# A change to a kernel

A Trainium2 kernel in Tile. Each change is traced through the code before it is run; then its result is given, and at the end why.

## The inputs

From the reference program:

~~~python
kernel_name = 'mk_xattn_ffn_d4_seqx_r8_2e6fd9'
~~~

The reference program's inputs, by name, type and shape:

~~~text
x: float32 [16, 128, 128]
ctx_1024: float32 [16, 128, 128]
mask_BxS2_bk0: bool [16, 128]
L0_xattn_wq: float32 [128, 128]
L0_xattn_bq: float32 [128]
L0_xattn_wk: float32 [128, 128]
L0_xattn_bk: float32 [128]
L0_xattn_wv: float32 [128, 128]
L0_xattn_bv: float32 [128]
L0_xattn_wo: float32 [128, 128]
L0_xattn_bo: float32 [128]
L0_ffn_w_r1: float32 [128, 32]
L0_ffn_b_r1: float32 [32]
L0_ffn_w_r2: float32 [32, 8]
L0_ffn_b_r2: float32 [8]
L0_ffn_w_h1: float32 [128, 32]
L0_ffn_b_h1: float32 [32]
L0_ffn_w_h2: float32 [32, 1]
L0_ffn_b_h2: float32 [1]
L0_ffn_expert_w1: float32 [8, 256, 64]
L0_ffn_expert_b1: float32 [8, 64]
L0_ffn_expert_w2: float32 [8, 64, 384]
L0_ffn_expert_b2: float32 [8, 384]
L0_ffn_w_s1: float32 [256, 64]
L0_ffn_b_s1: float32 [64]
L0_ffn_w_s2: float32 [64, 384]
L0_ffn_b_s2: float32 [384]
L0_ffn_shared_weight: float32 []
L0_ffn_w_f1: float32 [128, 256]
L0_ffn_b_f1: float32 [256]
L0_ffn_w_f2: float32 [256, 128]
L0_ffn_b_f2: float32 [128]
L0_ffn_integration_weight: float32 [128]
L0_ffn_mu: float32 [128]
L1_xattn_Wq: float32 [128, 128]
L1_xattn_bq: float32 [128]
L1_xattn_Wk: float32 [128, 128]
L1_xattn_bk: float32 [128]
L1_xattn_Wv: float32 [128, 128]
L1_xattn_bv: float32 [128]
L1_xattn_Wo: float32 [128, 128]
L1_xattn_bo: float32 [128]
L1_xattn_w1: float32 [64, 3]
L1_xattn_b1: float32 [64]
L1_xattn_w2: float32 [64, 64]
L1_xattn_b2: float32 [64]
L1_xattn_w3: float32 [1, 64]
L1_xattn_b3: float32 [1]
L1_ffn_router_w: float32 [128, 14]
L1_ffn_w1: float32 [14, 128, 256]
L1_ffn_b1: float32 [14, 256]
L1_ffn_w2: float32 [14, 256, 128]
L1_ffn_b2: float32 [14, 128]
L2_xattn_Wq1: float32 [128, 128]
L2_xattn_Wk1: float32 [128, 128]
L2_xattn_Wv1: float32 [128, 128]
L2_xattn_Wq2: float32 [128, 128]
L2_xattn_Wk2: float32 [128, 128]
L2_xattn_Wv2: float32 [128, 128]
L2_xattn_fc1_w: float32 [128, 128]
L2_xattn_fc1_b: float32 [128]
L2_xattn_fc2_w: float32 [128, 128]
L2_xattn_fc2_b: float32 [128]
L2_xattn_ln1_g: float32 [128]
L2_xattn_ln1_b: float32 [128]
L2_xattn_ln2_g: float32 [128]
L2_xattn_ln2_b: float32 [128]
L2_xattn_ln3_g: float32 [128]
L2_xattn_ln3_b: float32 [128]
L2_ffn_w_q: float32 [2048, 128]
L2_ffn_keys: float32 [8, 32, 2, 128]
L2_ffn_expert_down: float32 [1024, 128]
L2_ffn_expert_up: float32 [1024, 128]
L2_ffn_norm_w: float32 [128]
L3_xattn_Wq: float32 [128, 128]
L3_xattn_Wk: float32 [128, 128]
L3_xattn_Wv: float32 [128, 128]
L3_xattn_Wo: float32 [128, 128]
L3_xattn_bo: float32 [128]
L3_ffn_weight: float32 [128, 128]
L3_ffn_gate_w: float32 [8, 128]
L3_ffn_lora_U: float32 [8, 16, 128]
L3_ffn_lora_V: float32 [8, 128, 16]
~~~

## The kernel

This version passes the check below. Parts that the changes do not touch are left out, as marked.

~~~python
import math
from contextlib import ExitStack, nullcontext
import numpy as np
import concourse.bass as bass
import concourse.tile as tile
from concourse import mybir
from concourse._compat import with_exitstack
F32 = mybir.dt.float32
BF16 = mybir.dt.bfloat16
U8 = mybir.dt.uint8
U32 = mybir.dt.uint32
I32 = mybir.dt.int32
AF = mybir.ActivationFunctionType
ALU = mybir.AluOpType
AX = mybir.AxisListType
P = 128
NB = 16
GB = 4
NG = NB // GB
GT = GB * P
BIG = 1.0e30
ST = NB // 2
TILES = ST + 13
EW = 514
def _column(b):
    return np.reshape(b, (P, 1))
def _row(v):
    return np.broadcast_to(np.reshape(v, (1, -1)), (P, np.size(v)))
def _tall(a):
    return np.concatenate([a, np.zeros((P - a.shape[0], a.shape[1]), np.float32)])
def _packs(i):
# ... lines 32 to 122 left out
    packs["f2"] = [
# ... lines 124 to 128 left out
        ("sel", -np.concatenate([
            np.repeat(np.eye(32), 32, 1), np.tile(np.eye(32), (1, 32)), np.zeros((64, 1024)),
# ... lines 131 to 146 left out
        at, place = 0, {}
# ... lines 148 to 157 left out
def build(ctx: ExitStack, tc: tile.TileContext, x, ctxt, mask, packs, cols, out):
    nc = tc.nc
    PS = bass.MemoryType.PSUM
    const = ctx.enter_context(tc.tile_pool(name="const", bufs=1))
    weights = ctx.enter_context(tc.tile_pool(name="weights", bufs=1))
    dram = ctx.enter_context(tc.tile_pool(name="dram", bufs=1, space=bass.MemoryType.DRAM))
    small = ctx.enter_context(tc.tile_pool(name="small", bufs=4))
    psm = ctx.enter_context(tc.tile_pool(name="psm", bufs=2, space=PS))
    pss = ctx.enter_context(tc.tile_pool(name="pss", bufs=3, space=PS))
    X = const.tile([P, NB, P], F32, name="X")
    sb = {}
    widest = {k: max(packs[name].shape[1] for name in packs if name[0] == k) for k in "af"}
    def load(name):
        n = packs[name].shape[1]
        if name == "c":
            t = const.tile([P, n], F32, name="consts")
        else:
            t = weights.tile([P, widest[name[0]]], F32, name=f"weights_{name[0]}")
        nc.sync.dma_start(t[:, :n], packs[name])
        for key, (n, c, w) in cols[name].items():
            sb[f"{name}.{key}"] = t[:n, c : c + w]
    load("c")
    mask_sb = const.tile([P, NB * P], U8, name="mask_sb")
    mk = const.tile([P, NB], U8, name="mk")
    for n in range(NG):
        gb = slice(n * GB, (n + 1) * GB)
        nc.scalar.dma_start(X[:, gb, :], x.rearrange("b s d -> s b d")[:, gb, :])
        if n == 0:
            nc.scalar.dma_start(mask_sb, mask.rearrange("b s -> (b s)").partition_broadcast(P))
# ... lines 187 to 189 left out
    identb = const.tile([P, P], BF16, name="identb")
    nc.vector.tensor_copy(identb, ident)
    minus_half = const.tile([P, GB], F32, name="minus_half")
    nc.gpsimd.memset(minus_half, -0.5)
    def ps1(name):
        return psm.tile([P, 512], F32, tag="m", name=name)
    def ps2(name):
        return pss.tile([P, 2, 512], F32, tag="s", name=name)
    def mm(o, lhsT, rhs, start=True, stop=True):
        return nc.tensor.matmul(o, lhsT=lhsT, rhs=rhs, start=start, stop=stop)
    def rsqrt(o, v, eps, factor=None):
        w = v.shape[-1]
        ve = small.tile([P, w], F32, tag="rs_v")
        if factor is None:
            nc.vector.tensor_scalar_add(ve, v, eps)
        else:
            nc.vector.tensor_scalar(ve, v, factor, eps, ALU.mult, ALU.add)
        nc.gpsimd.tensor_tensor(o, ve, minus_half[:, :w], ALU.pow)
    def moments(xin, eps=1e-5, factor=None):
        st = small.tile([P, GB, 6], F32, tag="ln_st")
        mv = small.tile([P, GB, 2], F32, tag="ln_mv")
        for b in range(GB):
            nc.vector.bn_stats(st[:, b, :], xin[:, b, :])
            nc.vector.bn_aggr(mv[:, b, :], st[:, b, :])
        rstd = small.tile([P, GB], F32, tag="ln_rstd")
        rsqrt(rstd, mv[:, :, 1], eps, factor)
        return mv, rstd
    def layernorm(o, xin, eps=1e-5, factor=None):
        mv, rstd = moments(xin, eps, factor)
        for b in range(GB):
            last = nc.vector.tensor_scalar(
                o[:, b, :], xin[:, b, :], mv[:, b, 0:1], rstd[:, b : b + 1], ALU.subtract, ALU.mult
            )
        return last
    def transposed(o, xin, copy=None):
        pt = ps1("pt")
        for b in range(GB):
            nc.tensor.transpose(pt[:, b * P : (b + 1) * P], xin[:, b, :], ident)
        (copy or nc.scalar.copy)(o, pt)
    ctxT = const.tile([P, NB * P], F32, name="ctxT")
    arrivals = ExitStack()
    ctx_pool = arrivals.enter_context(tc.tile_pool(name="ctx", bufs=1, side="right"))
    ctx_sb = []
    for n in range(NG):
        t = ctx_pool.tile([P, GB, P], F32, name=f"ctx_sb{n}")
# ... lines 235 to 238 left out
    def grp(n):
        return slice(n * GB, (n + 1) * GB), slice(n * GT, (n + 1) * GT)
    nmss = []
    for j in range(2):
        nm = const.tile([P, 4, 4, 32], BF16, name=f"nms{j}")
        nc.gpsimd.memset(nm, 0.0)
        nmss.append(nm)
    parts = const.tile([P, 4, P], BF16, name="parts")
    ones = const.tile([P, P], BF16, name="ones")
    nc.gpsimd.memset(ones, 1.0)
    for b in range(GB):
        nc.vector.tensor_scalar_mul(parts[:, b], ones, sb["c.parts"][:, b : b + 1])
    issue = mybir.DependencyInfo(mybir.DependencyClass.NoSync, mybir.DependencyReason.DATA)
    def heads_attention(pk, scale, keep=None, cmask=None, cmaskT=None, warm=False, arrive=None,
                        finished=None, between=None):
        w = {k: sb[f"{pk}.{k}"] for k in cols[pk]}
        before = 6
        ahead = 11 if warm else 5
        alive = (ahead + 3) // GB + 1
        spread = before + 1 if warm else 3
        chain = []
        with tc.tile_pool(name=f"at_{pk}", bufs=2) as wk:
            if "qb" in w:
                qb = wk.tile([P, 1], F32, name="qb_s", bufs=1)
                nc.vector.tensor_scalar_mul(qb, w["qb"], scale)
            Vs = []
            for j in range(2):
                v = wk.tile([P, GB, 4, 160], F32, name=f"V{j}", bufs=1)
                nc.gpsimd.memset(v.rearrange("p b r x -> p (b r x)"), 0.0)
                Vs.append(v)
            group = {}
            def mmo(*args, **kw):
                ins = mm(*args, **kw).ins
                if chain:
                    tc.add_manual_dep(ins, chain[-1].name, issue, reason="order")
                chain.append(ins)
            def begin_norm(n):
                if arrive:
                    arrive(n, group[n - 1]["last"].ins if n else None)
                gb, _ = grp(n)
                xn = wk.tile([P, GB, P], F32, name="xn", bufs=1)
                with tc.issue_after(group[n - 1]["last"].ins) if n else nullcontext():
                    last = layernorm(xn, X[:, gb, :])
                nc.gpsimd.tensor_add(
                    X[:, gb, :], X[:, gb, :], w["bo"].unsqueeze(1).to_broadcast([P, GB, P])
                )
                group[n] = {"xn": xn, "nm": wk.tile([P, GB, 16], F32, name="nm", bufs=alive)}
                pk = ps1("pk")
                mm(pk, w["wk"], ctxT[:, grp(n)[1]])
                K = wk.tile([P, GT], F32, name="K", bufs=alive)
                with nullcontext() if n else tc.issue_after(last.ins):
                    if keep is not None:
                        nc.vector.scalar_tensor_tensor(
                            K, pk, w["kb"], mask_sb[:, grp(n)[1]], ALU.add, ALU.mult
# ... lines 293 to 297 left out
                    Kb = wk.tile([P, 4, GT], F32, name="Kb", bufs=1)
# ... lines 299 to 301 left out
            def begin_turn(n):
                xT = wk.tile([P, GT], F32, name="xT", bufs=1)
                transposed(xT, group[n]["xn"])
                group[n]["xT"] = xT
            def begin_queries(n):
# ... lines 307 to 309 left out
                Q = wk.tile([P, GT], F32, name="Q")
# ... lines 311 to 315 left out
                if warm:
                    for k, t in (("sq", Q), ("sk", d["K"])):
                        d[k] = wk.tile([P, GB], F32, name=f"t_{k}", bufs=alive)
# ... lines 319 to 321 left out
            def begin_blocks(n):
                Qb = wk.tile([P, 4, GT], F32, name="Qb", bufs=(spread + 3) // GB + 1)
                for g in range(4):
                    nc.scalar.activation(
                        Qb[:, g, :], group[n]["Q"], AF.Identity, scale=sb["c.gmask"][:, g : g + 1]
                    )
                group[n]["Qb"] = Qb
            def begin_values(n):
                V = Vs[n % 2]
# ... lines 331 to 344 left out
                group[n]["oT"] = wk.tile([P, GT], F32, name="oT")
# ... lines 346 to 369 left out
            def split(n, nm):
# ... lines 371 to 373 left out
                rest = wk.tile([P, GB, 4, 4], F32, name="rest", bufs=1)
# ... lines 375 to 382 left out
            def turn(n):
                pm = psm.tile([P, 1024], BF16, tag="m", name="pm")
                for g in range(4):
                    nc.tensor.transpose(
                        pm[:, g * P : (g + 1) * P],
                        nmss[n % 2][:, g].rearrange("p r j -> p (r j)"), identb,
                    )
                rows = wk.tile([P, 4, P], BF16, name="rows")
                nc.scalar.copy(rows.rearrange("p g q -> p (g q)"), pm[:, :512])
                group[n]["rows"] = rows
# ... lines 393 to 408 left out
            def over_keys(o, left, pTs):
                for g in range(4):
                    for r in range(4):
                        mmo(o[32 * r : 32 * r + 32], left(r, g),
                            pTs[r // 2][:, r % 2, g * P : (g + 1) * P], start=g == 0, stop=g == 3)
            def block_of_ones(r, g):
                return sb["c.sums"][:, 32 * g : 32 * g + 32]
            def inverse(s):
                y = wk.tile([P, P], F32, name="inv")
                nc.vector.reciprocal(y, s)
                return y
            def squared(i):
                Es = []
                for st in shifted(i):
                    E = wk.tile([P, 2, 512], F32, name="pT", bufs=6)
                    nc.scalar.activation(E, st, AF.Exp, scale=8.0**-0.5)
                    E2 = wk.tile([P, 2, 512], F32, name="E2", bufs=2)
                    nc.gpsimd.tensor_mul(E2, E, E)
                    Es.append((E, E2))
                return zip(*Es)
            def measured(i, Es, E2s):
                n, b = divmod(i, GB)
                if b == 0:
                    group[n]["var"] = wk.tile([P, GB], F32, name="t_var")
# ... lines 433 to 441 left out
            def apply_temperatures(n):
# ... lines 443 to 448 left out
                F = wk.tile([P, 3, 16, GB], F32, name="t_F", bufs=1)
# ... lines 450 to 458 left out
                h1 = wk.tile([64, 64], F32, name="t_h1", bufs=1)
# ... lines 460 to 462 left out
                h2 = wk.tile([64, 64], F32, name="t_h2", bufs=1)
# ... lines 464 to 466 left out
                c = wk.tile([P, 16, GB], F32, name="t_c", bufs=1)
# ... lines 468 to 473 left out
                own = wk.tile([P, 16, GB], F32, name="t_own", bufs=1)
                nc.vector.tensor_mul(own, c, hm)
                c2 = small.tile([P, GB], F32, tag="t_c2")
# ... lines 477 to 480 left out
            def exponents(i):
                pTs = []
                for st in shifted(i):
                    pT = wk.tile([P, 2, 512], F32, name="pT", bufs=6 if warm else 4)
                    if keep is not None:
                        nc.scalar.activation(pT, st, AF.Exp, bias=keep[1][:, i : i + 1])
                    else:
                        nc.scalar.activation(pT, st, AF.Exp)
                    pTs.append(pT)
                return pTs
            def weighted(i, pTs):
                n, b = divmod(i, GB)
                V, oT = Vs[n % 2], group[n]["oT"]
                av = ps1("av").rearrange("p (k q) -> p k q", k=4)
                over_keys(av[:, 0], lambda r, g: V[:, b, r, 32 * g : 32 * g + 32], pTs)
                over_keys(av[:, 1], block_of_ones, pTs)
                nc.vector.tensor_mul(oT[:, b * P : (b + 1) * P], av[:, 0], inverse(av[:, 1]))
                if warm and b == GB - 1:
                    lo = wk.tile([P, GT], F32, name="xT", bufs=1)
                    nc.vector.tensor_scalar_min(lo, oT, 0.0)
                    nc.vector.scalar_tensor_tensor(oT, oT, 0.0, lo, ALU.max, ALU.add)
            def finish(n):
                gb, _ = grp(n)
                oT = group.pop(n)["oT"]
                po = ps1("po")
                for b in range(GB):
                    mm(po[:, b * P : (b + 1) * P], oT[:, b * P : (b + 1) * P], w["wo"])
                nc.vector.tensor_add(X[:, gb, :], X[:, gb, :], po.rearrange("p (b d) -> p b d", b=GB))
            def due(at, of=GB):
                n, b = divmod(at, of)
                return n if b == 0 and 0 <= n < NG else None
# ... lines 512 to 542 left out
    def layer0_attention():
        w = {k: sb[f"a0.{k}"] for k in cols["a0"]}
        with tc.tile_pool(name="mask", bufs=1) as pool:
            pen = pool.tile([P, NB * P], BF16, name="pen")
            out = pool.tile([P, NB], F32, name="keys_out")
            def arrive(n, last):
                gt = grp(n)[1]
                transposed(ctxT[:, gt], ctx_sb[n])
                nc.scalar.activation(
                    pen[:, gt], mask_sb[:, gt], AF.Identity, bias=w["pen"][:, 1:2],
                    scale=w["pen"][:, 0:1],
                )
                if n == 1:
                    with tc.issue_after(last):
                        nc.vector.tensor_scalar(out, mk, 1.0e5, -1.0e5, ALU.mult, ALU.add)
            heads_attention("a0", 8.0**-0.5, keep=(pen, out), arrive=arrive)
        arrivals.close()
    def layer0_ffn():
        w = {k: sb[f"f0.{k}"] for k in cols["f0"]}
        HT = GT // 2
        with tc.tile_pool(name="f0w", bufs=2) as wk:
            sw = wk.tile([P, 2], F32, name="sw", bufs=1)
# ... lines 565 to 567 left out
            half = wk.tile([P, 2], F32, name="half", bufs=1)
            nc.vector.tensor_scalar_mul(half[:, 0:1], w["iw"], 0.5)
            nc.vector.tensor_scalar_mul(half[:, 1:2], w["b_h2"], 0.5)
            mid = wk.tile([P, 1], F32, name="mid", bufs=1)
            nc.gpsimd.memset(mid, 0.5)
            selm = wk.tile([P, 4 * P], BF16, name="selm", bufs=1)
            nc.vector.tensor_copy(selm, w["selm"])
            eb2 = wk.tile([P, 384], BF16, name="eb2", bufs=1)
# ... lines 576 to 582 left out
            for j in range(2):
                Ts.append(wk.tile([P, 2, GB, 4, 32], F32, name=f"T{j}", bufs=1))
                nc.gpsimd.memset(Ts[j].rearrange("p k b t e -> p (k b t e)"), 0.0)
                T32s.append(wk.tile([P, 2, GT], F32, name=f"T32{j}", bufs=1))
                T16s.append(wk.tile([P, 2, GT], BF16, name=f"T16{j}", bufs=1))
                hss.append(wk.tile([P, HT], F32, name=f"hs{j}", bufs=1))
                hhs.append(wk.tile([P, HT], F32, name=f"hh{j}", bufs=1))
# ... lines 590 to 592 left out
                Ws.append(wk.tile([P, 3, GT], F32, name=f"W{j}", bufs=1))
                nc.vector.tensor_copy(Ws[j][:, 2, :], sw[:, 0:1].to_broadcast([P, GT]))
            group = {}
            def routing(n):
                gb, _ = grp(n)
                xn = wk.tile([P, GB, P], F32, name="xn", bufs=1)
                layernorm(xn, X[:, gb, :])
                yield
                I = wk.tile([P, GT], F32, name="I0")
# ... lines 602 to 605 left out
                hr = wk.tile([32, GT], F32, name="hr", bufs=1)
# ... lines 607 to 611 left out
                L = wk.tile([P, GB, 8], F32, name="L")
# ... lines 613 to 618 left out
                gt = wk.tile(sh, F32, name="gt", bufs=1)
                eq = wk.tile(sh, F32, name="eq", bufs=1)
# ... lines 621 to 627 left out
                rank = wk.tile([P, GB, 8], F32, name="rank")
                nc.vector.tensor_reduce(rank, gt, AX.X, ALU.add)
                top = wk.tile([P, GB], F32, name="top")
                nc.vector.tensor_reduce(top, L, AX.X, ALU.max)
                E = wk.tile([P, GB, 8], F32, name="E")
                nc.vector.tensor_sub(E, L, top.unsqueeze(2).to_broadcast([P, GB, 8]))
                nc.scalar.activation(E, E, AF.Exp)
                T = Ts[n % 2]
# ... lines 636 to 641 left out
                own = wk.tile([P, GB, 8], F32, name="own")
                nc.vector.tensor_add(own, T[:, 0, :, 3, :8], T[:, 1, :, 3, :8])
                den = wk.tile([P, GB], F32, name="den")
# ... lines 645 to 661 left out
                M = wk.tile([P, 2, 4, GT], BF16, name="M")
# ... lines 663 to 675 left out
            def step(j, I, v, T16, M, W):
# ... lines 677 to 682 left out
                hm = wk.tile([P, 2, 4, HT], F32, name="hm")
                for c in range(0, 4, 2):
# ... lines 685 to 690 left out
                    he = wk.tile([P, 2, HT], F32, name="he")
# ... lines 692 to 697 left out
                def control(part):
                    ds_ = slice(part * P, (part + 1) * P)
                    pc = ps2("pc").rearrange("p r (k t) -> p (r k) t", k=2)
                    mm(pc[:, 2, :], w["ws2"][:, ds_], hs)
                    for c in range(4):
                        at = c * 384 + part * P
                        mm(pc[:, :2, :], w["ew2"][:, at : at + P], hm[:, :, c, :], start=c == 0,
                           stop=False)
                    mm(pc[:, :2, :], eb2[:, ds_], T16, start=False)
                    return pc[:, :3, :]
                def three(name):
                    return wk.tile([P, 3, HT], F32, name=name)
                def thrice(t):
                    return t.unsqueeze(1).to_broadcast([P, 3, HT])
                err = wk.tile([P, HT], F32, name="err")
# ... lines 713 to 730 left out
                vn = wk.tile([P, HT], F32, name="vn", bufs=4)
# ... lines 732 to 736 left out
                u = wk.tile([P, HT], F32, name="u")
                nc.vector.tensor_add(u, g[:, 0, :], g[:, 1, :])
                nc.vector.tensor_add(u, u, g[:, 2, :])
                xn = wk.tile([P, HT], F32, name="xnext")
# ... lines 741 to 745 left out
                hf = wk.tile([P, 2, HT], F32, name="hf")
# ... lines 747 to 754 left out
                halt = wk.tile([P, HT], F32, name="halt")
# ... lines 756 to 759 left out
                refined = wk.tile([P, HT], F32, name="refined")
# ... lines 761 to 764 left out
                In = wk.tile([P, HT], F32, name="In", bufs=4)
# ... lines 766 to 798 left out
    tables = [
        {k: dram.tile([TILES * P, P], F32, name=f"{k}{j}") for k in ("rows", "outs")}
        for j in range(2)
    ]
    zero = const.tile([P, P], F32, name="zero")
    nc.gpsimd.memset(zero, 0.0)
    def clear_tables():
        for d in tables:
            nc.sync.dma_start(
                d["rows"].rearrange("(t p) d -> p t d", p=P),
                zero.unsqueeze(1).to_broadcast([P, TILES, P]),
            )
    def layer1_ffn(wk):
        w = {k: sb[f"f1.{k}"] for k in cols["f1"]}
        earlier = wk.tile([P, P], BF16, name="earlier", bufs=1)
        nc.vector.tensor_copy(earlier, w["earlier"])
        state = []
        for j in range(2):
            d = dict(tables[j])
            d["xn"] = wk.tile([P, ST, P], F32, name="xn", bufs=1)
            d["H"] = wk.tile([P, ST, 14], BF16, name="H")
            d["S"] = wk.tile([P, ST + 1, 14], BF16, name="S")
            nc.vector.memset(d["S"][:, 0, :], 0.0)
            d["prob"] = wk.tile([P, ST], F32, name="prob")
            state.append(d)
        def routing(n):
# ... lines 825 to 830 left out
            xT = wk.tile([P, GT], F32, name="xT", bufs=1)
# ... lines 832 to 837 left out
            L = wk.tile(sh, F32, name="L")
            nc.vector.tensor_copy(L, pl.rearrange("p (b e) -> p b e", b=GB))
            top = small.tile([P, GB], F32, tag="top")
            nc.vector.tensor_reduce(top, L, AX.X, ALU.max)
            nc.vector.tensor_sub(L, L, top.unsqueeze(2).to_broadcast(sh))
            lead = wk.tile(sh, F32, name="lead")
            nc.vector.tensor_single_scalar(lead, L, 0.0, ALU.is_equal)
            nc.vector.tensor_mul(lead, lead, w["at"].unsqueeze(1).to_broadcast(sh))
            first = small.tile([P, GB], F32, tag="first")
# ... lines 847 to 854 left out
        def places(k):
            d = state[k]
            H, S = d["H"], d["S"]
            N = ST * 14
# ... lines 859 to 862 left out
            full = wk.tile([P, 14, ST], F32, name="full", bufs=1)
# ... lines 864 to 867 left out
            count = small.tile([P, 14], F32, tag="count")
            nc.vector.tensor_reduce(count, full, AX.X, ALU.add)
            below = wk.tile([P, 14, 14], F32, name="below", bufs=1)
# ... lines 871 to 874 left out
            at = small.tile([P, 14], F32, tag="at")
            nc.vector.tensor_reduce(at, below, AX.X, ALU.add)
            sh = [P, ST, 14]
            row = wk.tile(sh, F32, name="row", bufs=1)
# ... lines 879 to 883 left out
            pos = wk.tile([P, ST], F32, name="pos")
            nc.vector.tensor_reduce(pos, row, AX.X, ALU.add)
            place = wk.tile([P, ST], U32, name="place")
# ... lines 887 to 898 left out
            upto = wk.tile([1, TILES, 14], F32, name="upto", bufs=1)
# ... lines 900 to 903 left out
            ex = wk.tile([1, TILES], F32, name="ex")
            nc.vector.tensor_reduce(ex, upto, AX.X, ALU.add)
            where = wk.tile([1, TILES], I32, name="where")
# ... lines 907 to 909 left out
        def biases(k):
            d = state[k]
            H = d["H"]
            for m in range(2):
# ... lines 914 to 917 left out
                HT = wk.tile([P, GT], F32, name="xT", bufs=1)[:14]
# ... lines 919 to 925 left out
        def add(i, p, y):
            nc.vector.scalar_tensor_tensor(X[:, i, :], y, p, X[:, i, :], ALU.mult, ALU.add)
        def tiles(k):
# ... lines 929 to 933 left out
            for t in range(0, TILES, 3):
                of = wk.tile([P, 3, P], F32, name="of", bufs=3)
# ... lines 936 to 942 left out
                for r in range(3):
                    wt = wk.tile([P, EW], F32, name="wt", bufs=3)
# ... lines 945 to 949 left out
                rT = wk.tile([P, 3 * P], F32, name="rT", bufs=3)
                nc.scalar.copy(rT, pt[:, : 3 * P])
                ph = ps2("ph").rearrange("p u (c x) -> p (u c) x", c=2)
                hs = [wk.tile([P, 2, P], F32, name="h", bufs=4) for _ in range(3)]
# ... lines 954 to 967 left out
                y = wk.tile([P, 3 * P], F32, name="rT", bufs=3)
# ... lines 969 to 971 left out
        def back(k):
            d = state[k]
            gs = [wk.tile([P, GB, P], F32, name="g", bufs=2) for _ in range(2)]
# ... lines 975 to 985 left out
    def layer2_attention(wk):
        w = {k: sb[f"a2.{k}"] for k in cols["a2"]}
        scale = 8.0**-0.5
        sh = [P, GB, P]
        causal_mask = wk.tile(sh, BF16, name="causal_mask", bufs=1)
        nc.vector.tensor_copy(causal_mask, sb["c.causal"].unsqueeze(1).to_broadcast(sh))
        causal_mask = causal_mask.rearrange("p b k -> p (b k)")
        nought = wk.tile([P, 1], BF16, name="nought", bufs=1)
        nc.vector.memset(nought, 0.0)
        shift = wk.tile([P, 1], F32, name="shift", bufs=1)
# ... lines 996 to 999 left out
        A = wk.tile([P, 2, P], F32, name="A", bufs=1)
        nc.scalar.copy(A.rearrange("p k d -> p (k d)"), pw[:, : 2 * P])
        def tokens(tag, bufs):
            return wk.tile(sh, F32, name=tag, bufs=bufs)
        def features(tag, bufs):
            return wk.tile([P, GT], F32, name=tag, bufs=bufs)
        def projected(o, pp, weight, right):
            mm(pp, weight, right)
            nc.scalar.copy(o, pp)
            return o
        def values(o, pp, left, weight):
            for b in range(GB):
                bs = slice(b * P, (b + 1) * P)
                mm(pp[:, bs], left[:, bs], weight)
            nc.scalar.copy(o, pp)
            return o
        def summed(left, right, more):
            pz = ps1("pz")
            for b in range(GB):
                bs = slice(b * P, (b + 1) * P)
                mm(pz[:, bs], left[:, bs], right(bs), stop=False)
                nc.tensor.matmul(
                    pz[:, bs], lhsT=more[:, bs], rhs=ident, start=False, stop=True, is_transpose=True
                )
            return pz.rearrange("p (b d) -> p b d", b=GB)
        def weights(qT, kT, causal):
            pe = ps2("pe")
            e, few = pe[:, 0, :], pe[:, 1, : 2 * GB]
            for b in range(GB):
                mm(few[:, b : b + 1], kT[:, b * P : (b + 1) * P], qT[:, b * P : b * P + 1])
            yield
            mm(e, identb, causal_mask if causal else nought.to_broadcast([P, GT]), stop=False)
            for b in range(GB):
                bs = slice(b * P, (b + 1) * P)
                mm(e[:, bs], qT[:, bs], kT[:, bs], start=False, stop=False)
            seen = small.tile([P, GB], BF16, tag="seen")
# ... lines 1036 to 1039 left out
            gone = small.tile([P, GB], BF16, tag="gone")
            nc.vector.tensor_scalar(gone, few[:, GB:], w["key"], -BIG, ALU.is_le, ALU.mult)
            yield
            for b in range(GB):
# ... lines 1044 to 1047 left out
            top = small.tile([P, GB], F32, tag="top")
            nc.vector.tensor_reduce(top, e.rearrange("p (b k) -> p b k", b=GB), AX.X, ALU.max)
            nc.vector.tensor_scalar(top, top, -0.1 * BIG, -scale, ALU.max, ALU.mult)
            yield
            E = tokens("E", 3)
            total = small.tile([P, GB], F32, tag="total")
            for b in range(GB):
                nc.scalar.activation(
                    E[:, b, :], e[:, b * P : (b + 1) * P], AF.Exp, bias=top[:, b : b + 1], scale=scale,
                    accum_out=total[:, b : b + 1],
                )
            yield
            nc.vector.reciprocal(total, total)
            for b in range(GB):
                nc.scalar.mul(E[:, b, :], E[:, b, :], total[:, b : b + 1])
            yield
            return E
        def turned(E):
            pT = features("T", 9)
            transposed(pT, E)
            return pT
        def centred(r):
            mv, rstd = moments(r)
            yield
            low = small.tile([P, GB], F32, tag="low")
            nc.vector.scalar_tensor_tensor(low, mv[:, :, 0], -1.0, rstd, ALU.mult, ALU.mult)
            x = tokens("x", 4)
            for b in range(GB):
                nc.scalar.activation(
                    x[:, b, :], r[:, b, :], AF.Identity, bias=low[:, b : b + 1],
                    scale=rstd[:, b : b + 1],
                )
            return x
        def normed(x, *kinds):
            pt = ps1("pt")
            for b in range(GB):
                nc.tensor.transpose(pt[:, b * P : (b + 1) * P], x[:, b, :], ident)
            outs = []
            for gain, b in kinds:
                xT = features("T", 9)
                nc.scalar.activation(xT, pt, AF.Identity, bias=b, scale=gain)
                outs.append(xT)
            return outs
        context = {}
        def prepare(n):
            cT = ctxT[:, grp(n)[1]]
            k2 = projected(features("k2", 4), ps1("pk2"), A[:, 1, :], cT)
            yield
            context[n] = k2, values(features("v2", 4), ps1("pv2"), cT, w["Wv2"])
            yield
        def chain(n):
            gb, _ = grp(n)
            mv, rstd = moments(X[:, gb, :])
            yield
            x = tokens("x", 4)
            for b in range(GB):
                nc.vector.tensor_scalar(
                    x[:, b, :], X[:, n * GB + b, :], mv[:, b, 0:1], rstd[:, b : b + 1],
                    ALU.subtract, ALU.mult,
                )
            nc.gpsimd.tensor_add(X[:, gb, :], X[:, gb, :], w["ln3_b"].unsqueeze(1).to_broadcast(sh))
            yield
            xT = features("T", 9)
            transposed(xT, x)
            yield
            q = projected(features("q", 2), ps1("pq"), A[:, 0, :], xT)
            yield
            v = values(features("v", 2), ps1("pv"), xT, w["Wv1"])
            E = yield from weights(q, xT, True)
            pT = turned(E)
            yield
            r = summed(pT, lambda bs: v[:, bs], xT)
            yield
            x = yield from centred(r)
            yield
            xT, = normed(x, (w["ln1_gT"], w["ln1_bT"]))
            yield
            k2, v2 = context[n]
            E = yield from weights(xT, k2, False)
            pT = turned(E)
            yield
            r = summed(pT, lambda bs: v2[:, bs], xT)
            yield
            x = yield from centred(r)
            yield
            xT, more = normed(x, (w["ln2_gT"], w["ln2_bT"]), (w["ln2_gT"], shift))
            yield
            pp = ps1("pp")
            mm(pp, w["fc1_w"], xT)
            h = features("T", 9)
            nc.scalar.activation(h, pp, AF.Relu, bias=w["fc1_bT"])
            yield
            r = summed(h, lambda bs: w["fc2_w"], more)
            yield
            mv, rstd = moments(r)
            for b in range(GB):
                nc.vector.scalar_tensor_tensor(
                    r[:, b, :], r[:, b, :], mv[:, b, 0:1], w["ln3_g"], ALU.subtract, ALU.mult
                )
            yield
            for b in range(GB):
                at = X[:, n * GB + b, :]
                nc.vector.scalar_tensor_tensor(
                    at, r[:, b, :], rstd[:, b : b + 1], at, ALU.mult, ALU.add
                )
            yield
        return prepare, chain
    def layer2_ffn(wk):
        w = {k: sb[f"f2.{k}"] for k in cols["f2"]}
        none = wk.tile([P, 512], BF16, name="none", bufs=1)
        nc.gpsimd.memset(none, 0.0)
        whole = wk.tile([P, P], F32, name="whole", bufs=1)
        nc.gpsimd.memset(whole, 0.0)
        pk = ps1("pk")
        for c in range(16):
            mm(pk[:, c * 32 : (c + 1) * 32], w["w_q"][:, c * P : (c + 1) * P],
               w["keys"][:, c * 32 : (c + 1) * 32])
        keys = wk.tile([P, 512], F32, name="keys", bufs=1)
        nc.vector.tensor_copy(keys, pk)
        nc.vector.tensor_reduce(
            whole[:, :64], keys.rearrange("p (h k) -> p k h", h=8), AX.X, ALU.add
        )
        group = {}
        def begin(n):
            gb, _ = grp(n)
            xn = wk.tile([P, GB, P], F32, name="xn", bufs=1)
            layernorm(xn, X[:, gb, :], 1e-6 * 1e-5, 1.0 + 1e-6)
            xT = wk.tile([P, GT], F32, name="xT")
            transposed(xT, xn, lambda o, i: nc.scalar.mul(o, i, w["norm_w"]))
            pt = ps1("pt")
            mm(pt, whole, xT)
            tT = wk.tile([P, GT], F32, name="tT")
            nc.scalar.copy(tT, pt)
            group[n] = xT, tT
        def gelus(i):
            n, b = divmod(i, GB)
            pg = ps2("pg")
            for c in range(8):
                mm(pg[:, c // 4, c % 4 * P : (c % 4 + 1) * P], w["down"][:, c * P : (c + 1) * P],
                   group[n][0][:, b * P : (b + 1) * P])
            G = wk.tile([P, 8, P], F32, name="G")
            nc.scalar.activation(G, pg.rearrange("p r (c t) -> p (r c) t", c=4), AF.Gelu)
            return G
        def similar(i):
            n, b = divmod(i, GB)
            psim = ps1("psim")
            mm(psim, group[n][0][:, b * P : (b + 1) * P], keys)
            sim = wk.tile([P, 8, 2, 32], F32, name="sim", bufs=3)
            nc.scalar.copy(sim.rearrange("p h s k -> p (h s k)"), psim)
            return sim
        def thresholds(sim):
            best = wk.tile([P, 8, 2, 8], F32, name="best")
            for h in range(8):
                for s_ in range(2):
                    nc.vector.max(best[:, h, s_, :], sim[:, h, s_, :])
                if h % 2:
                    yield
            sums = wk.tile([P, 8, 8, 8], F32, name="sums", bufs=1)
            sh = [P, 8, 8, 8]
            nc.gpsimd.tensor_add(
                sums, best[:, :, 0, :].unsqueeze(3).to_broadcast(sh),
                best[:, :, 1, :].unsqueeze(2).to_broadcast(sh),
            )
            yield
            m8 = wk.tile([P, 8, 8], F32, name="m8")
            for h in range(8):
                nc.vector.max(m8[:, h, :], sums[:, h].rearrange("p a b -> p (a b)"))
                if h in (3, 6):
                    yield
            out = wk.tile([P, 8, 8], F32, name="out")
            nc.scalar.activation(out, m8, AF.Relu)
            yield out
        def grid(sim, h):
            C = wk.tile([P, 32, 32], F32, name="C", bufs=9)
            sh = [P, 32, 32]
            nc.gpsimd.tensor_add(
                C, sim[:, h, 0, :].unsqueeze(2).to_broadcast(sh),
                sim[:, h, 1, :].unsqueeze(1).to_broadcast(sh),
            )
            return C
        def opened(i):
            n, b = divmod(i, GB)
            tT = group[n][1][:, b * P : (b + 1) * P]
            pc = ps2("pc")
            for r in range(2):
                mm(pc[:, r, :], none[:, :P], none, start=True, stop=False)
            for k in range(8):
                mm(pc[:, k // 4, k % 4 * P : (k % 4 + 1) * P], w["sel"][:, k * P : (k + 1) * P], tT,
                   start=False, stop=False)
            return pc
        def taken(pc, h, C, m8):
            at = C.rearrange("p i j -> p (i j)")
            nc.vector.match_replace(at, m8[:, h, :], at, 0.0)
            for k in range(8):
                nc.tensor.matmul(
                    pc[:, k // 4, k % 4 * P : (k % 4 + 1) * P],
                    lhsT=C[:, 4 * k : 4 * k + 4, :].rearrange("p i j -> p (i j)"), rhs=ident,
                    start=False, stop=h == 7 and k % 4 == 3, is_transpose=True,
                )
        def weighted(pc, G):
            nc.vector.scalar_tensor_tensor(
                G, pc.rearrange("p r (c t) -> p (r c) t", c=4), -1.0, G, ALU.mult, ALU.mult
            )
            return G
        def summed(i, A):
            po = ps1("po")[:, :P]
            for c in range(8):
                mm(po, A[:, c, :], w["up"][:, c * P : (c + 1) * P], start=c == 0, stop=c == 7)
            nc.vector.tensor_add(X[:, i, :], X[:, i, :], po)
# ... lines 1257 to 1259 left out
        for at in range(4):
# ... lines 1261 to 1263 left out
        for i in range(NB):
# ... lines 1265 to 1269 left out
            for h in range(8):
# ... lines 1271 to 1273 left out
                taken(pc, h, Cs.pop(8 * i + h), m8)
                if h == 2 and last is not None:
                    summed(i - 1, last)
                if h == 4:
                    G = gelus(i)
# ... lines 1279 to 1285 left out
    def layers_1_and_2():
        waiting = []
        def step():
            if waiting and next(waiting[0], waiting) is waiting:
                del waiting[0]
        def one(part):
            return next(part, waiting) is not waiting
        def together(*parts):
            parts = list(parts)
            while parts:
                parts = [part for part in parts if one(part)]
                yield
        def after(*parts):
            for part in parts:
                yield from part
        def pairs(part):
            while one(part):
                one(part)
                yield
        with ExitStack() as left:
            with tc.tile_pool(name="f1w", bufs=2, side="right") as wf:
# ... lines 1307 to 1309 left out
                def finished(n):
                    if n < NG - 1:
                        waiting.append(routing(n))
                    if n == 1:
                        waiting.append(places(0))
                    if n == 2:
                        waiting.append(first)
                heads_attention("a1", 1.0, warm=True, finished=finished, between=step)
                load("a2")
                waiting[:] = [part for part in waiting if part is not first]
                for part in waiting:
                    for _ in part:
                        pass
                for _ in together(first, after(routing(NG - 1), places(1), biases(0))):
                    pass
                prepare, attention = layer2_attention(
                    left.enter_context(tc.tile_pool(name="a2w", bufs=2))
                )
                contexts = [prepare(n) for n in range(NG)]
                half = together(
                    attention(0), attention(1), after(*contexts)
                )
                second, others = tiles(1), back(0)
                one(second)
                one(others)
                for _ in together(second, after(others, pairs(half)), biases(1)):
                    pass
                load("f2")
# ... lines 1338 to 1343 left out
            with tc.tile_pool(name="f2w", bufs=2, side="right") as wk:
# ... lines 1345 to 1348 left out
                chains = after(attention(2), attention(3))
                for _ in forward:
                    if chains and not one(chains):
                        chains = None
                        load("a3")
    def layer3_attention():
        with tc.tile_pool(name="causal", bufs=1) as pool:
            masks = []
            for k in ("causal", "causalT"):
                m = pool.tile([P, 4, P], BF16, name=f"m_{k}")
                nc.vector.tensor_copy(m, sb[f"c.{k}"].unsqueeze(1).to_broadcast([P, 4, P]))
                masks.append(m.rearrange("p g k -> p (g k)"))
            heads_attention("a3", 8.0**-0.5, cmask=masks[0], cmaskT=masks[1])
    def layer3_ffn():
        w = {k: sb[f"f3.{k}"] for k in cols["f3"]}
        with tc.tile_pool(name="f3w", bufs=2) as wk:
            for n in range(NG):
                gb, _ = grp(n)
                xn = wk.tile([P, GB, P], F32, name="xn")
                layernorm(xn, X[:, gb, :])
                xT = wk.tile([P, GT], F32, name="xT")
                transposed(xT, xn)
                pg, pt = ps1("pg")[:, : GB * 8], ps2("pt")[:, 0, :]
                for b in range(GB):
# ... lines 1373 to 1377 left out
                top = small.tile([P, GB], F32, tag="top")
                nc.vector.tensor_reduce(top, g3, AX.X, ALU.max)
                gate = wk.tile(sh, F32, name="gate")
                nc.vector.tensor_sub(gate, g3, top.unsqueeze(2).to_broadcast(sh))
                nc.scalar.activation(gate, gate, AF.Exp)
                total = small.tile([P, GB], F32, tag="total")
                nc.vector.tensor_reduce(total, gate, AX.X, ALU.add)
                nc.vector.tensor_scalar_mul(total, total, 16.0)
                nc.vector.reciprocal(total, total)
                nc.vector.tensor_mul(gate, gate, total.unsqueeze(2).to_broadcast(sh))
                tg = wk.tile([P, GB, P], F32, name="tg")
# ... lines 1389 to 1393 left out
                tT = wk.tile([P, GT], F32, name="tT")
                transposed(tT, tg)
                po = ps2("po")[:, 0, :]
                for b in range(GB):
                    bs = slice(b * P, (b + 1) * P)
                    mm(po[:, bs], xT[:, bs], w["weight"], start=True, stop=False)
                    mm(po[:, bs], tT[:, bs], w["V"], start=False, stop=True)
                nc.vector.tensor_add(X[:, gb, :], X[:, gb, :], po.rearrange("p (b d) -> p b d", b=GB))
                nc.sync.dma_start(out.rearrange("b s d -> s b d")[:, gb, :], X[:, gb, :])
    for phase, following in (
        (layer0_attention, "f0"), (layer0_ffn, "a1"), (layers_1_and_2, "f1"),
# ... lines 1405 to 1410 left out
def kernel(**inputs):
    import concourse.bacc as bacc
    from concourse.bass_utils import run_bass_kernel_spmd
    cols, packed = _columns(_packs(inputs))
    arrays = {
# ... lines 1416 to 1421 left out
    ap = {
        k: nc.dram_tensor(k, a.shape, mybir.dt.from_np(a.dtype), kind="ExternalInput").ap()
        for k, a in arrays.items()
    }
    out = nc.dram_tensor("out", (NB, P, P), F32, kind="ExternalOutput").ap()
# ... lines 1427 to 1433 left out
~~~

## The check

Each version is built for the chip and then run in the instruction-level simulator with its race detector on. The run must end, and the outputs must be finite and agree with the reference within bounds. A version can fail by a data race, a semaphore race, a deadlock, NaN or inf, wrong values, a read of memory that it has not written, or a refusal by the build. The simulator fills memory that was never written with NaN and refuses most reads of bytes that still belong to an earlier tile. Tile gives a tile its slot at its first write; tiles of one tag take their slots in the order in which the code first writes them, while other ready work may be reordered; a deadlock over slots is found when the kernel is built.

## Change 1, to the kernel above

~~~diff
--- before.py
+++ after.py
@@ -197,23 +197,44 @@
         return pss.tile([P, 2, 512], F32, tag="s", name=name)
     def mm(o, lhsT, rhs, start=True, stop=True):
         return nc.tensor.matmul(o, lhsT=lhsT, rhs=rhs, start=start, stop=stop)
-    def rsqrt(o, v, eps, factor=None):
+    def rsqrt(o, v, eps, factor=None, aside=None):
         w = v.shape[-1]
         ve = small.tile([P, w], F32, tag="rs_v")
-        if factor is None:
+        if aside is not None:
+            nc.scalar.activation(ve, v, AF.Identity, bias=aside, scale=1.0 if factor is None else factor)
+        elif factor is None:
             nc.vector.tensor_scalar_add(ve, v, eps)
         else:
             nc.vector.tensor_scalar(ve, v, factor, eps, ALU.mult, ALU.add)
         nc.gpsimd.tensor_tensor(o, ve, minus_half[:, :w], ALU.pow)
-    def moments(xin, eps=1e-5, factor=None):
+    def moments(xin, eps=1e-5, factor=None, aside=None):
         st = small.tile([P, GB, 6], F32, tag="ln_st")
         mv = small.tile([P, GB, 2], F32, tag="ln_mv")
         for b in range(GB):
             nc.vector.bn_stats(st[:, b, :], xin[:, b, :])
             nc.vector.bn_aggr(mv[:, b, :], st[:, b, :])
         rstd = small.tile([P, GB], F32, tag="ln_rstd")
-        rsqrt(rstd, mv[:, :, 1], eps, factor)
+        rsqrt(rstd, mv[:, :, 1], eps, factor, aside)
         return mv, rstd
+    def column(name, v):
+        t = const.tile([P, 1], F32, name=name)
+        nc.gpsimd.memset(t, v)
+        return t
+    def scaled(o, xin, mv, rstd, aside):
+        low = small.tile([P, GB], F32, tag="low")
+        if aside:
+            minus = small.tile([P, GB], F32, tag="minus")
+            nc.scalar.mul(minus, mv[:, :, 0], -1.0)
+            for b in range(GB):
+                nc.scalar.mul(low[:, b : b + 1], minus[:, b : b + 1], rstd[:, b : b + 1])
+        else:
+            nc.vector.scalar_tensor_tensor(low, mv[:, :, 0], -1.0, rstd, ALU.mult, ALU.mult)
+        for b in range(GB):
+            nc.scalar.activation(
+                o[:, b, :], xin[:, b, :], AF.Identity, bias=low[:, b : b + 1],
+                scale=rstd[:, b : b + 1],
+            )
+        return o
     def layernorm(o, xin, eps=1e-5, factor=None):
         mv, rstd = moments(xin, eps, factor)
         for b in range(GB):
@@ -1046,8 +1067,9 @@
                    stop=b == GB - 1)
             yield
             top = small.tile([P, GB], F32, tag="top")
-            nc.vector.tensor_reduce(top, e.rearrange("p (b k) -> p b k", b=GB), AX.X, ALU.max)
-            nc.vector.tensor_scalar(top, top, -0.1 * BIG, -scale, ALU.max, ALU.mult)
+            most = pe[:, 1, 2 * GB : 3 * GB]
+            nc.vector.tensor_reduce(most, e.rearrange("p (b k) -> p b k", b=GB), AX.X, ALU.max)
+            nc.vector.tensor_scalar(top, most, -0.1 * BIG, -scale, ALU.max, ALU.mult)
             yield
             E = tokens("E", 3)
             total = small.tile([P, GB], F32, tag="total")
@@ -1066,18 +1088,10 @@
             pT = features("T", 9)
             transposed(pT, E)
             return pT
-        def centred(r):
-            mv, rstd = moments(r)
-            yield
-            low = small.tile([P, GB], F32, tag="low")
-            nc.vector.scalar_tensor_tensor(low, mv[:, :, 0], -1.0, rstd, ALU.mult, ALU.mult)
-            x = tokens("x", 4)
-            for b in range(GB):
-                nc.scalar.activation(
-                    x[:, b, :], r[:, b, :], AF.Identity, bias=low[:, b : b + 1],
-                    scale=rstd[:, b : b + 1],
-                )
-            return x
+        def centred(r, aside):
+            mv, rstd = moments(r, aside=aside)
+            yield
+            return scaled(tokens("x", 4), r, mv, rstd, aside is not None)
         def normed(x, *kinds):
             pt = ps1("pt")
             for b in range(GB):
@@ -1095,16 +1109,11 @@
             yield
             context[n] = k2, values(features("v2", 4), ps1("pv2"), cT, w["Wv2"])
             yield
-        def chain(n):
+        def chain(n, aside=None):
             gb, _ = grp(n)
-            mv, rstd = moments(X[:, gb, :])
-            yield
-            x = tokens("x", 4)
-            for b in range(GB):
-                nc.vector.tensor_scalar(
-                    x[:, b, :], X[:, n * GB + b, :], mv[:, b, 0:1], rstd[:, b : b + 1],
-                    ALU.subtract, ALU.mult,
-                )
+            mv, rstd = moments(X[:, gb, :], aside=aside)
+            yield
+            x = scaled(tokens("x", 4), X[:, gb, :], mv, rstd, aside is not None)
             nc.gpsimd.tensor_add(X[:, gb, :], X[:, gb, :], w["ln3_b"].unsqueeze(1).to_broadcast(sh))
             yield
             xT = features("T", 9)
@@ -1118,7 +1127,7 @@
             yield
             r = summed(pT, lambda bs: v[:, bs], xT)
             yield
-            x = yield from centred(r)
+            x = yield from centred(r, aside)
             yield
             xT, = normed(x, (w["ln1_gT"], w["ln1_bT"]))
             yield
@@ -1128,7 +1137,7 @@
             yield
             r = summed(pT, lambda bs: v2[:, bs], xT)
             yield
-            x = yield from centred(r)
+            x = yield from centred(r, aside)
             yield
             xT, more = normed(x, (w["ln2_gT"], w["ln2_bT"]), (w["ln2_gT"], shift))
             yield
@@ -1139,7 +1148,7 @@
             yield
             r = summed(h, lambda bs: w["fc2_w"], more)
             yield
-            mv, rstd = moments(r)
+            mv, rstd = moments(r, aside=aside)
             for b in range(GB):
                 nc.vector.scalar_tensor_tensor(
                     r[:, b, :], r[:, b, :], mv[:, b, 0:1], w["ln3_g"], ALU.subtract, ALU.mult
@@ -1154,6 +1163,7 @@
         return prepare, chain
     def layer2_ffn(wk):
         w = {k: sb[f"f2.{k}"] for k in cols["f2"]}
+        eps = column("eps2", 1e-6 * 1e-5)
         none = wk.tile([P, 512], BF16, name="none", bufs=1)
         nc.gpsimd.memset(none, 0.0)
         whole = wk.tile([P, P], F32, name="whole", bufs=1)
@@ -1171,7 +1181,7 @@
         def begin(n):
             gb, _ = grp(n)
             xn = wk.tile([P, GB, P], F32, name="xn", bufs=1)
-            layernorm(xn, X[:, gb, :], 1e-6 * 1e-5, 1.0 + 1e-6)
+            scaled(xn, X[:, gb, :], *moments(X[:, gb, :], None, 1.0 + 1e-6, eps), True)
             xT = wk.tile([P, GT], F32, name="xT")
             transposed(xT, xn, lambda o, i: nc.scalar.mul(o, i, w["norm_w"]))
             pt = ps1("pt")
@@ -1285,6 +1295,7 @@
         summed(NB - 1, last)
     def layers_1_and_2():
         waiting = []
+        eps = column("eps", 1e-5)
         def step():
             if waiting and next(waiting[0], waiting) is waiting:
                 del waiting[0]
@@ -1346,7 +1357,7 @@
                 one(forward)
                 for _ in half:
                     pass
-                chains = after(attention(2), attention(3))
+                chains = after(attention(2, eps), attention(3, eps))
                 for _ in forward:
                     if chains and not one(chains):
                         chains = None
~~~

### Trace

1. The diff, hunk by hunk.
   - `rsqrt` gains `aside`: `ve` (tag `rs_v`, [128, 4] F32) may be written by an `nc.scalar.activation` Identity with a bias pointer instead of by a vector op. `moments` passes `aside` on.
   - `column` is new: a [128, 1] F32 tile in `const`, set by a gpsimd memset.
   - `scaled` is new: tag `low` (already in use), a new tag `minus` in `small`, and four activations.
   - `weights`: the maximum goes to `most = pe[:, 1, 2 * GB : 3 * GB]` in PSUM, and `top` is written from it.
   - `centred` calls `scaled`. `chain` takes `aside` and replaces the vector subtract-multiply with `scaled`.
   - `layer2_ffn`: `eps2` column, and `begin` uses `scaled(..., *moments(...), True)`.
   - `layers_1_and_2`: `eps` column, and groups 2 and 3 get `eps`.

2. Arguments first. `moments(X[:, gb, :], None, 1.0 + 1e-6, eps)` binds eps=None, factor=1.000001 and aside=the column. In `rsqrt`, `aside is not None` is tested first, so the None is never used as a number. Result: `ve = 1.000001 * var + 1e-11`, which is what `tensor_scalar(ve, v, factor, eps, ALU.mult, ALU.add)` gave. For groups 2 and 3, factor is None, so scale=1.0 and bias=1e-5. The starred call gives `scaled(xn, X[:, gb, :], mv, rstd, True)`: five arguments for five parameters. `attention(0)` leaves aside=None, and `centred(r, None)` then calls `scaled(..., False)`, since `aside is not None` is False. All three uses of the two old names in `chain` are rewritten, and `layernorm` still passes eps and factor in the same positions.

3. Who writes the columns before they are read? `eps = column("eps", 1e-5)` runs at the top of `layers_1_and_2`, before any chain. `eps2` is traced at the top of `layer2_ffn`, ahead of `begin`. Do the two share one slot of a bufs=1 pool? Both come from a variable `t`, but the names differ. The four `ctx_sb{n}` tiles are also built in a variable `t` with distinct names in a bufs=1 pool, and all four are kept in `ctx_sb`; where no `tag=` is given, as here, a distinct name therefore makes a distinct tag. Neither column is ever rewritten.

4. `rsqrt` with `aside`: input `mv[:, :, 1]` is [128, 4] at step 2, output is [128, 4], bias is [128, 1]. All are F32 in SBUF at partition 0. The Trainium skill's ScalarE page gives `func(scale * in + bias)` with a per-partition pointer bias, so the operands are legal. The following `nc.gpsimd.tensor_tensor(o, ve, minus_half[:, :w], ALU.pow)` touches SBUF only. ScalarE writing `ve` and GpSimd reading it is a dependence between tiles, for which Tile emits the wait.

5. `scaled` with aside=True. `minus[:, 0:4] = -mean`; then for b=0, `low[:, 0:1] = minus[:, 0:1] * rstd[:, 0:1]`, likewise up to b=3, which fills all four columns. The activation for b computes `rstd*x - mean*rstd`. No column of `low` is read unwritten. `minus` to `low` to bias are read-after-writes on one engine; tracked tile accesses give each a wait, so queue order is not relied on. The pointer multiplier form `nc.scalar.mul(out, in, ap)` appears in printed code on `E` with `total[:, b : b + 1]`.

6. aside=False: `low` comes from the vector instruction that `centred` had. Its inputs are `mv[:, :, 0]` and `rstd`, both SBUF from partition 0, so no pair starts in different quadrants. In `chain`, xin is X in SBUF; in `centred`, xin is `r` in PSUM, read by ScalarE, which the PSUM page allows.

7. Is X overwritten before `scaled` has read it? `nc.gpsimd.tensor_add(X[:, gb, :], ...)` is traced after the four activations, so it is a write after their reads, and Tile orders it across engines. In `begin`, X is only read.

8. Could `low`, `minus` or `x` slots close a cycle? `low` and `minus` have four slots each. Within one call, no yield separates their writes from their last reads, so a fifth `low` waits only on reads that stand earlier in the code. Those reads need an `x` or `xn` slot. In a chain, each `x` is consumed by `transposed` or `normed` before the chain asks for the next, so two interleaved chains hold at most two of four. `xn` has one slot, and `begin` finishes `transposed(xT, xn, ...)` in the same call. `ln_mv` and `ln_rstd` live across the same yields as before: at most two chains plus one `begin`, under four. Every wait points backwards in code order.

9. Now `most`. pe is [128, 2, 512] F32, so `pe[:, 0]` and `pe[:, 1]` are one 2 KiB bank each. `few` is columns 0–7 of the second and `most` is columns 8–11, bytes 32–47: no overlap. The reduce has one PSUM tensor input (`e`) and writes 4-byte elements, so the narrow-write rule is not met, and the one-PSUM-input limit holds. `tensor_scalar` then reads one PSUM input and writes SBUF.

10. Could a matmul touch that second bank while VectorE uses it, or wipe the value? The first-column matmuls into `few` are followed by `gone`, which reads `few[:, GB:]` before the reduce in code. The reduce depends on `e`, filled by later matmuls. Lines 1036–1039 and 1044–1047 are partly left out; the printed tail `stop=b == GB - 1)` precedes the reduce, so whatever bank they write is traced earlier and ordered by Tile's same-bank tracking within the tensor. After the reduce no printed matmul writes this pe. The skill's PSUM page says a `first_mm` clears bits and not data, and that VectorE writes leave the bits alone; a VectorE read returns the written data either way. ScalarE's Exp reads the first bank, and `most` sits in the other.

11. Values: `top = max(most, -0.1*BIG) * -scale`, as before. `x*rstd - mean*rstd` differs from `(x-mean)*rstd` by F32 rounding, and `centred` already used it on comparable data. In `begin`, `keys`, `sim` and `tT` all derive from the same `xT`, so the selection stays consistent with itself.

12. Space: two padded columns plus four `minus` slots, a few hundred bytes per partition at most. The full total cannot be formed, as pool lines are left out. Late tags in an outer pool also occur with `t_c2`, taken from `small` inside the `at_` pool.

13. Weighing: no fault follows from the printed lines. The riskiest new access is the VectorE write and read of `most` in a bank that matmuls used; `few, most` being disjoint columns of one tracked tile, with `nc.vector.tensor_scalar(top, most, ...)` as its only reader, closes it. The remaining doubt is SBUF room for the late `const` tiles and rounding near ties. The forecast is that the version passes.

Verdict before the run: it passes the check (chance of passing: 88 in 100).

### Result

The version passed the check. It also gave the right result on a Trainium2 chip.

## Why change 1 passed

A near version deadlocked:

~~~text
DeadlockException: Deadlock detected!
Tile eps_7332 (needed by I-7333, InstMemset from kernel.py::221) is waiting for a slot of tag 'eps' (without tag= or offset=, a tile's tag is its name) of pool 'const' (bufs=1); all of that tag's slots are held by eps_3283.
Tile weights_a_9343 (needed by I-9344, InstDMACopy from kernel.py::176) is waiting for a slot of tag 'weights_a' (without tag= or offset=, a tile's tag is its name) of pool 'weights' (bufs=1); all of that tag's slots are held by weights_a_6152.
[cut]
~~~

From that version to this one:

~~~diff
--- before.py
+++ after.py
@@ -217,6 +217,6 @@
         rsqrt(rstd, mv[:, :, 1], eps, factor, aside)
         return mv, rstd
-    def columns(v):
-        t = const.tile([P, 1], F32, name="eps")
+    def column(name, v):
+        t = const.tile([P, 1], F32, name=name)
         nc.gpsimd.memset(t, v)
         return t
@@ -1164,5 +1164,5 @@
     def layer2_ffn(wk):
         w = {k: sb[f"f2.{k}"] for k in cols["f2"]}
-        eps = columns(1e-6 * 1e-5)
+        eps = column("eps2", 1e-6 * 1e-5)
         none = wk.tile([P, 512], BF16, name="none", bufs=1)
         nc.gpsimd.memset(none, 0.0)
@@ -1296,5 +1296,5 @@
     def layers_1_and_2():
         waiting = []
-        eps = columns(1e-5)
+        eps = column("eps", 1e-5)
         def step():
             if waiting and next(waiting[0], waiting) is waiting:
~~~

The easiest place to break was the pair of epsilon columns in `const`, a pool of one slot per tag. `eps = column("eps", 1e-5)` is set at the top of `layers_1_and_2` and still read by `attention(2, eps)` and `attention(3, eps)`. Those chains are advanced only after `one(forward)`, and `layer2_ffn`, taken here to be `forward` (its binding is left out), creates its own column before its groups begin. So the second column is first written while the first still has readers to come. `t = const.tile([P, 1], F32, name=name)` with `"eps2"` gives it a tag, and so a slot, of its own.

The near version used `name="eps"` for both. Its message says `eps_7332`, needed by the memset I-7333, waits for tag `eps`, `bufs=1`, held by `eps_3283`. The message also states the rule: without `tag=` or `offset=`, a tile's tag is its name. The holder could be released only after reads written later in the code, and the build found no order in which the wait ends. The second line, `weights_a_9343` waiting for `weights_a_6152`, is likely `load("a3")` stuck behind the same block; the cut message does not show the link.

Another new access, `most`, occupies columns 8 to 11 beside `few` in 0 to 7, and its one reader is traced after its write.

The trace in hindsight. The forecast was right. Step 3 decided it: without `tag=` or `offset=`, distinct names make distinct tags, inferred from `ctx_sb{n}` and confirmed by the near version's message. It did not say that the first column's readers come after the second's memset, and step 13 ranked `most` above it.

Step 2, "All three uses of the two old names in `chain`": `chain` has four such calls, two of `moments` and two of `centred`; all four are rewritten.

Step 11, "`keys`, `sim` and `tT` all derive from the same `xT`": `keys` comes from `w["w_q"]` and `w["keys"]`; only `sim` and `tT` use `xT`.

Step 10 rested partly on left-out lines of `weights`. The result settles the SBUF room, and rounding for these inputs.

To carry over. When a helper that allocates from a `bufs=1` pool is called twice and the first tile is read after the second's first write, check that the two tiles get different tags (without `tag=` or `offset=`, different names).
